# A change to a kernel

A Trainium2 kernel in raw Bass. Each change is traced through the code before it is run; then its result is given, and at the end why.

## The kernel

This version passes the check below. Parts that the changes do not touch are left out, as marked.

~~~python
from contextlib import ExitStack
import concourse.bass as bass
from concourse import mybir
F32 = mybir.dt.float32
BF16 = mybir.dt.bfloat16
I32 = mybir.dt.int32
ALU = mybir.AluOpType
ACT = mybir.ActivationFunctionType
AX_X = mybir.AxisListType.X
P = 128
ROUND = 12582912.0
def xattn_ffn_kernel(
# ... lines 13 to 16 left out
):
    B, L, D = x.shape
    T = ctx_1024.shape[1]
    KC = D // P
    TC = 3
    TP = T // TC
# ... lines 23 to 34 left out
    HID = L1_ffn_w1.shape[0]
    HC = HID // P
# ... lines 37 to 39 left out
    NT = B * L // P
    NCH = 4
    CH = NT // NCH
    assert TP * TC == T and KS + 3 <= P and NG % 2 == 0 and B % 2 == 0
    assert NT * P == B * L and CH * NCH == NT and NT % 2 == 0
# ... lines 45 to 49 left out
    with ExitStack() as ctx:
        def alloc(stack, name, shape, dt=F32):
            return stack.enter_context(nc.sbuf_tensor(name, shape, dt))
        def sb(name, shape, dt=F32):
            return alloc(ctx, name, shape, dt)
        def sem(name):
            return ctx.enter_context(nc.semaphore(name))
        xs = sb("x_stream", [L, B, D])
        v_all = sb("v_all", [P, B * TC * D])
        v_view = v_all[:, :].rearrange("p (b n) -> p b n", b=B)
        ident = sb("ident", [P, P])
# ... lines 61 to 86 left out
        w2T = eb("w2T", [P, HC, D], BF16)
# ... lines 88 to 101 left out
        cnat = [b1(f"cnat{i}", [TP, TC, D]) for i in range(2)]
# ... lines 103 to 109 left out
        prT = b1("prT", [TP, TC, L])
# ... lines 111 to 153 left out
        vaug = [b3(f"vaug{i}", [TP, TC, H * VW + VPAD]) for i in range(3)]
# ... lines 155 to 160 left out
        xt4 = alloc(s4, "x_tiles", [P, NT, D])
# ... lines 162 to 183 left out
        rw1 = stage(HC * D, HC, D)
        rw2 = stage(KC * HID, KC, HID)
        wjunk = stage(HC * D)
# ... lines 187 to 195 left out
        assert at[0] <= B * TC * D
        at[0] = 0
        yt4 = stage(NT * D, NT, D)
        n2_bc = stage(HID)
        w1T4 = stage(KC * HID // 2).bitcast(BF16).rearrange("p (k n) -> p k n", k=KC)
        w2T4 = stage(HC * D // 2).bitcast(BF16).rearrange("p (c n) -> p c n", c=HC)
        xq4 = [stage(D) for _ in range(2)]
        xqT = stage(KC * P // 2).bitcast(BF16).rearrange("p (k l) -> p k l", k=KC)
        th, uh, gh, hq4 = ([stage(HID) for _ in range(2)] for _ in range(4))
        sq4 = stage(HID)
        hqT = stage(HC * P // 2).bitcast(BF16).rearrange("p (c l) -> p c l", c=HC)
        ot4 = [stage(D) for _ in range(2)]
        am4 = [stage(16) for _ in range(2)]
        assert at[0] <= B * TC * D
        bank = ctx.enter_context(nc.psum_tensor("bank", [P, 8, 512], F32))
        def banks(i, n):
            return bank[:, i:i + n, :].rearrange("p a b -> p (a b)")
        KT1 = bank[:, 0:2, 0:T]
        XT1 = bank[:, 2, 0:KC * L].rearrange("p (k l) -> p k l", k=KC)
        QT1 = bank[:, 2, KC * L:2 * KC * L].rearrange("p (k l) -> p k l", k=KC)
        S1 = bank[0:L, 3, 0:T]
        V1 = banks(4, 2)[0:TP, 0:TC * D]
        PT1 = bank[0:TP, 6, 0:TC * L].rearrange("p (c l) -> p c l", c=TC)
        AT1 = bank[:, 7, 0:KC * L].rearrange("p (k l) -> p k l", k=KC)
        O1 = bank[0:L, 7, KC * L:KC * L + D]
        LIN = [banks(4 * s, 2)[0:L, :].rearrange("p (t d) -> p t d", t=GB) for s in range(2)]
        YT = [bank[:, 4 * s + 2:4 * s + 4, 0:GN] for s in range(2)]
        LINQ = [bank[:, 4 * s:4 * s + 2, 0:GN] for s in range(2)]
        A3 = [bank[:, i, 0:T] for i in range(3)]
        B3 = [bank[:, 3 + i, 0:4 * L] for i in range(3)]
        PV3 = bank[:, 6, 0:HQ * L].rearrange("p (g l) -> p g l", g=HQ)
        F3 = bank[0:L, 7, :].rearrange("p (g n) -> p g n", g=HQ)
        OT3 = bank[:, 7, 0:KC * L].rearrange("p (k l) -> p k l", k=KC)
# ... lines 229 to 235 stand in the diff
        W_SUMS = W_DEQ
        def sems(names):
            return [sem(n) for n in names.split()]
        (attn1_w_loaded, x_loaded, attn2_w_loaded, ffn1_q_loaded, ffn1_small_loaded,
         broadcasts_loaded, ffn2_w_loaded) = sems(
            "attn1_w_loaded x_loaded attn2_w_loaded ffn1_q_loaded ffn1_small_loaded "
            "broadcasts_loaded ffn2_w_loaded")
        (identity_made, weight_job_made, weight_job_copied, bk_spread, deq_made, abs_w_summed,
         ternary_w_made, dve_setup_steps, bias_parts_made, bias_parts_in_place, x_stats_made,
         pool_setup_steps) = sems(
            "identity_made weight_job_made weight_job_copied bk_spread deq_made abs_w_summed "
# ... lines 247 to 297 left out
        (x_stored, y_stored, y_tiles_in, x_tiles_in, ternary_w_stored, ffn2_weights_in, ffn2_constants_made,
         y_made, x_factor_steps, x_rounded, x_int_turned, x_intT_ready, hidden_made, relu_made,
         squares_made, activation_made, hidden_weighted, square_sum_made, hidden_root_steps,
         hidden_factor_steps, hidden_factor_made, hidden_rounded, hidden_int_turned, hidden_intT_ready,
         ffn2_out_made, result_made) = sems(
            "x_stored y_stored y_tiles_in x_tiles_in ternary_w_stored ffn2_weights_in ffn2_constants_made "
            "y_made x_factor_steps x_rounded x_int_turned x_intT_ready hidden_made relu_made "
            "squares_made activation_made hidden_weighted square_sum_made hidden_root_steps "
            "hidden_factor_steps hidden_factor_made hidden_rounded hidden_int_turned hidden_intT_ready "
            "ffn2_out_made result_made")
        out_stored = [sem(f"out_stored{i}") for i in range(2)]
        def row(b):
            return bass.ds(b, 1)
        def apart(eng, passed):
            eng.sem_inc(passed, 1)
        def over_groups(eng, step):
            step(0, 0, 0)
            step(1, 1, 0)
            with eng.Fori(1, NG // 2 - 1) as i:
# ... lines 317 to 320 left out
        def over_batches(eng, step, tail=0):
            step(0, 0, 0)
            step(1, 1, 0)
            with eng.Fori(0, (B - 2 - tail) // 2) as i:
# ... lines 325 to 328 left out
        def over_thirds(eng, step):
            turns = (B - 3) // 3
            step(0, 0, 0)
            with eng.Fori(0, turns) as i:
# ... lines 333 to 337 left out
        def over_tiles(eng, step, head, tail):
            for i in range(head):
                step(i, i % 2, i // 2)
            with eng.Fori(0, (NT - head - tail) // 2) as i:
                step(2 * i + head, 0, i + head // 2)
                step(2 * i + head + 1, 1, i + head // 2)
            for i in range(NT - tail, NT):
                step(i, i % 2, i // 2)
        block = ctx.enter_context(nc.Block())
        @block.sync
        def _(sp):
# ... lines 349 to 384 left out
            def load_ctx(b, par, n):
                if not isinstance(b, int) or b >= 2:
                    sp.wait_ge(attn1_attended, b - 1)
                sp.dma_start(cnat[par][:, :, :],
                             ctx_1024[row(b)].rearrange("o (c p) d -> p (o c) d", p=TP)).then_inc(ctx_in[par], 16)
# ... lines 390 to 398 left out
            def store_k(b, par, n):
                sp.wait_ge(k_part3_made, b + 1)
                for s in range(3):
                    for c in range(KC):
                        sp.dma_start(kd[row(b), s, :, c * H8:(c + 1) * H8].rearrange("o d h t -> (o d) h t"),
                                     kp[par][:, s, c]).then_inc(k_stored[par], 16)
            with sp.Fori(0, (B - 2) // 2) as i:
# ... lines 406 to 415 left out
            with sp.Fori(0, NG // 2) as i:
# ... lines 417 to 427 left out
            def load_half(b, par, half):
                heads = slice(half * H8, (half + 1) * H8)
                at_row = 0
                for part, reps in ((0, 3), (1, 2), (2, 1)):
                    n = reps * DH
                    one = kd[row(b), part, :, heads].rearrange("o d h t -> (o d) (h t)")
# ... lines 434 to 436 left out
                    sp.dma_start(qs[par][at_row:at_row + n, half * H8 * L:(half + 1) * H8 * L],
                                 qd[0:parts, row(b), half].rearrange("s o d h l -> d (s o) (h l)")).then_inc(half_in[half][par], 16)
# ... lines 439 to 446 left out
            def store_x(b):
                sp.wait_ge(x_after_attn2, b + 1)
                apart(sp, passed_sp)
                if not isinstance(b, int) or b >= 1:
                    sp.wait_ge(x_stored, 16 * b)
                apart(sp, passed_sp)
                sp.dma_start(xd[row(b)].rearrange("o l d -> l (o d)"),
                             xs[:, row(b), :].rearrange("p o d -> p (o d)")).then_inc(x_stored, 16)
            def store_y(b):
                sp.wait_ge(y_made, b + 1)
                apart(sp, passed_sp)
                sp.dma_start(yd[row(b)].rearrange("o l d -> l (o d)"),
                             xs[:, row(b), :].rearrange("p o d -> p (o d)")).then_inc(y_stored, 16)
            def tiles_of(rows_dram, c):
                flat = rows_dram.rearrange("b l d -> (b l) d")
                return flat[c * CH * P:(c + 1) * CH * P].rearrange("(i p) d -> p i d", p=P)
            def load_y(c, stored):
                assert (c + 1) * CH * P <= stored * L
                sp.wait_ge(y_stored, 16 * stored)
                if c >= 1:
                    sp.wait_ge(y_tiles_in, 16 * c)
                sp.dma_start(yt4[:, c * CH:(c + 1) * CH, :], tiles_of(yd, c)).then_inc(y_tiles_in, 16)
            sp.wait_ge(q_stored[0], 96)
            for half in range(2):
                load_half(0, 0, half)
            for s in range(2):
                sp.wait_ge(q_stored[s], 96 * (NG // 2))
            everywhere_late(n1_bc[:, :], L1_ffn_norm1_w, D)
            for half in range(2):
                load_half(1, 1, half)
            rows_m(0, 0)
            for half in range(2):
# ... lines 479 to 488 stand in the diff
                if not isinstance(b, int) or b < B - 1:
                    rows_m(b + 1, (par + 1) % 3)
# ... lines 491 to 496 stand in the diff
                    sp.wait_ge(ffn2_weights_in, 16)
                    everywhere_late(n2_bc, L1_ffn_norm2_w, HID)
                    sp.dma_start(w1T4.rearrange("p k n -> p (k n)"), wd[0]).then_inc(ffn2_weights_in, 16)
                    sp.dma_start(w2T4.rearrange("p c n -> p (c n)"), wd[1]).then_inc(ffn2_weights_in, 16)
            for b in range(4):
                moves(b, b % 3)
            turns = (B - 3) // 3 - 1
            with sp.Fori(0, turns) as i:
                moves(3 * i + 4, 1)
# ... lines 506 to 509 left out
            store_y(B - 2)
            store_x(B - 1)
            sp.wait_ge(values_weighed, 12 * B)
            sp.wait_ge(x_stored, 16 * B)
            for c in range(NCH):
                sp.dma_start(xt4[:, c * CH:(c + 1) * CH, :], tiles_of(xd, c)).then_inc(x_tiles_in, 16)
            store_y(B - 1)
            load_y(NCH - 1, B)
            out_tiles = out.rearrange("b l d -> (b l) d").rearrange("(i p) d -> i p d", p=P)
            def store_out(i, par, n):
                sp.wait_ge(result_made, i + 1)
                apart(sp, passed_sp)
                sp.dma_start(out_tiles[row(i)].rearrange("o p d -> p (o d)"), ot4[par]).then_inc(out_stored[par], 16)
            over_tiles(sp, store_out, 2, 2)
            for par in range(2):
                sp.wait_ge(out_stored[par], 16 * (NT // 2))
        @block.gpsimd
        def _(pool):
            pool.memset(ident[:, :], 0.0).then_inc(pool_setup_steps, 1)
# ... lines 529 to 536 left out
            pool.affine_select(out=ident[:, :], in_=ident[:, :], compare_op=ALU.not_equal, fill=1.0,
                               base=0, pattern=[[-1, P]], channel_multiplier=1).then_inc(pool_setup_steps, 1)
            pool.wait_ge(pool_setup_steps, 5)
            pool.tensor_copy(identb[:, :], ident[:, :]).then_inc(identity_made, 1)
# ... lines 541 to 549 left out
            def norm_x(b, par, n):
# ... lines 551 to 556 left out
                pool.tensor_tensor(xr[:, :], xs[:, row(b), :].rearrange("p o d -> p (o d)"),
                                   rs1[:, row(b)].broadcast_to([L, D]), ALU.mult).then_inc(attn1_x_scaled, 1)
                pool.wait_ge(attn1_x_scaled, b + 1)
                pool.tensor_tensor(xn[par][:, :], xr[:, :], nmr1[:, row(b)].broadcast_to([L, D]),
                                   ALU.add).then_inc(attn1_x_normed, 1)
                pool.tensor_tensor(xbv[par][:, :], xs[:, row(b), :].rearrange("p o d -> p (o d)"),
# ... lines 563 to 573 left out
            def root2(b):
                pool.wait_ge(ffn1_row_stats, 3 * b + 3)
                pool.tensor_tensor(nmr1[:, row(b)], mvx[:, row(b), 1], epsc[0:L, 0:1], ALU.add).then_inc(ffn1_row_roots, 1)
                pool.wait_ge(ffn1_row_roots, b + 1)
                pool.tensor_tensor(rs1[:, row(b)], nmr1[:, row(b)], mhalf[0:L, 0:1], ALU.pow)
# ... lines 579 to 603 left out
            def roots(i, more):
                for k in range(NBLK):
# ... lines 606 to 608 left out
                    elif more:
# ... lines 610 to 613 left out
            with pool.Fori(0, NG // 2 - 1) as i:
# ... lines 615 to 617 left out
            def lay_v(b, par, n):
                if not isinstance(b, int) or b >= 3:
                    pool.wait_ge(values_weighed, 12 * (b - 2))
                pool.tensor_copy(vaug[par][:, :, 0:H * VW].rearrange("p c (h w) -> p c h w", w=VW)[:, :, :, 0:DH],
                                 v_view[0:TP, row(b), :].rearrange("p o (c h w) -> p (o c) h w", c=TC, w=DH)
                                 ).then_inc(v_laid_out, 1)
                x_row = xs[:, row(b), :].rearrange("p o d -> p (o d)")
                pool.tensor_tensor(x_row, x_row, bout_bc[0:L, :], ALU.add).then_inc(x_plus_bout_made, 1)
            def factors4(b):
# ... lines 627 to 632 left out
                v, at = mv4[:, row(b), 1], row(b)
# ... lines 634 to 642 left out
                link(pool.tensor_tensor(rr4[:, at], mv4[:, row(b), 0], rs4[:, at], ALU.mult))
            def norm_y(b):
                x_row = xs[:, row(b), :].rearrange("p o d -> p (o d)")
                pool.wait_ge(x_stored, 16 * (b + 1))
                apart(pool, passed_pool)
                pool.tensor_tensor(x_row, x_row, rs4[:, row(b)].broadcast_to([L, D]), ALU.mult).then_inc(ffn2_row_factor_steps, 1)
                pool.wait_ge(ffn2_row_factor_steps, 10 * b + 9)
                apart(pool, passed_pool)
                pool.tensor_tensor(x_row, x_row, rr4[:, row(b)].broadcast_to([L, D]), ALU.subtract).then_inc(ffn2_row_factor_steps, 1)
# ... lines 652 to 674 left out
            with pool.Fori(0, (B - 3) // 3) as i:
# ... lines 676 to 689 left out
            def root_h(i, par):
                pool.wait_ge(square_sum_made, i + 1)
                apart(pool, passed_pool)
                pool.tensor_scalar(am4[par][:, 4:5], am4[par][:, 3:4], 1.0 / HID, RMS_EPS, ALU.mult, ALU.add).then_inc(hidden_root_steps, 1)
                pool.wait_ge(hidden_root_steps, 2 * i + 1)
                pool.tensor_tensor(am4[par][:, 5:6], am4[par][:, 4:5], mhalf[:, 0:1], ALU.pow).then_inc(hidden_root_steps, 1)
            def step4(i, par, n):
                weigh_h(i, par)
                root_h(i, par)
            pool.wait_ge(ffn2_weights_in, 64)
            over_tiles(pool, step4, 2, 2)
        @block.scalar
        def _(act):
            job = [0]
            def leave(dst, src, bias=None):
                act.wait_ge(weight_job_made, job[0] + 1)
                if bias is None:
                    act.activation(dst, src, ACT.Copy).then_inc(weight_job_copied, 1)
                else:
                    act.activation(dst, src, ACT.Copy, bias=bias).then_inc(weight_job_copied, 1)
                job[0] += 1
            def jb():
                return bank[:, job[0] % 8, :]
# ... lines 713 to 729 left out
            for k in range(KC):
                for half in range(2):
                    leave(w1T[:, k, half * 512:(half + 1) * 512], jb(), bias=-ROUND)
            for c in range(0, HC, 2):
                leave(w2T[:, c:c + 2, :], jb().rearrange("p (k d) -> p k d", k=2), bias=-ROUND)
            stage_end(act, "act", 1)
            def att_out(b, par):
                act.wait_ge(attn1_attended, b + 1)
                act.activation(atT[:, :, :], AT1, ACT.Copy).then_inc(attn1_attended_copied, 1)
            def step1(b, par, n):
                act.wait_ge(attn1_inputs_turned, b + 1)
                act.activation(ctxT[:, 1, :], KT1[:, 1, :], ACT.Copy).then_inc(ctxT_half1_ready, 1)
# ... lines 742 to 744 left out
                act.activation(pr[:, :], S1, ACT.Exp, bias=ebias[:, :], accum_out=psum_row[:, :]).then_inc(attn1_probs_made, 1)
# ... lines 746 to 748 left out
                act.activation(kp[par][:, 0], KT1, ACT.Copy).then_inc(k_part1_made, 1)
                act.wait_ge(next_v_made, b + 1)
                act.activation(v_view[0:TP, row(b), :].rearrange("p o n -> p (o n)"), V1, ACT.Copy).then_inc(next_v_copied, 1)
# ... lines 752 to 754 left out
            def plain(i, s):
                act.wait_ge(rows_turned[s], 4 * i + 1)
                act.activation(hT[s][:, :, :], YT[s], ACT.Copy).then_inc(features_ready[s], 1)
            def gelu(i, k, s):
                act.wait_ge(rows_turned[s], 4 * i + k + 2)
                for c in range(KC):
                    last = act.activation(yT[s][:, c, :], YT[s][:, c, :], ACT.Gelu,
                                          bias=bcol[:, k, c:c + 1], scale=gcol[:, k, c:c + 1])
                last.then_inc(features_ready[s], 1)
            def turn2(i, more):
                for k in range(NBLK):
# ... lines 766 to 768 left out
                    elif more:
# ... lines 770 to 775 left out
            with act.Fori(0, NG // 2 - 1) as i:
                turn2(i, True)
            turn2(NG // 2 - 1, False)
            def rows_out(e, s):
                act.wait_ge(q_rows_turned, e + 1)
                act.activation(yT[s][:, :, :], YT[s], ACT.Copy).then_inc(q_features_ready, 1)
            def q_one(e, s, n):
# ... lines 783 to 785 left out
                act.activation(qp[s][:, 0], LINQ[s], ACT.Copy, scale=DH ** -0.5).then_inc(q_parts12_made, 1)
            def q_two(e, s):
                act.wait_ge(q_rest_part3_made, 2 * e + 1)
                act.activation(qp[s][:, 1], qr[:, :, :], ACT.Copy).then_inc(q_parts12_made, 1)
# ... lines 790 to 802 left out
            def pv_out(b):
                act.wait_ge(values_weighed, 12 * b + 12)
                act.activation(pvs[:, :, :], PV3, ACT.Copy).then_inc(weighed_copied, 1)
            def o_out(b):
                act.wait_ge(heads_turned, b + 1)
                act.activation(oT[:, :, :], OT3, ACT.Copy).then_inc(headsT_ready, 1)
            def m_out(b):
                act.wait_ge(minus_max_turned, b + 1)
                act.activation(mrow[:, :], M3, ACT.Copy).then_inc(minus_max_rows_ready, 1)
            def step3(b, par, n):
                if not isinstance(b, int) or b >= 1:
                    pv_out(b - 1)
                for u in range(12):
                    exps(b, u)
                    if u == 3 and (not isinstance(b, int) or b >= 1):
                        o_out(b - 1)
                    if u == 10 and (not isinstance(b, int) or b < B - 1):
                        m_out(b + 1)
            def xq_out(i):
                act.wait_ge(x_int_turned, i + 1)
                act.activation(xqT, XT4, ACT.Copy, bias=-ROUND).then_inc(x_intT_ready, 1)
            m_out(0)
            over_thirds(act, step3)
            pv_out(B - 1)
            xq_out(0)
            o_out(B - 1)
            def relu(i, par):
                if not isinstance(i, int) or i >= 2:
                    act.wait_ge(hidden_weighted, i - 1)
                act.wait_ge(hidden_made, i + 1)
                act.activation(th[par], H4[par], ACT.Relu, scale=am4[par][:, 8:9]).then_inc(relu_made, 1)
            def square(i, par):
                if not isinstance(i, int) or i >= 2:
                    act.wait_ge(activation_made, i - 1)
                act.wait_ge(relu_made, i + 1)
                act.activation(uh[par], th[par], ACT.Square).then_inc(squares_made, 1)
            def squares(i, par):
                if not isinstance(i, int) or i >= 2:
                    act.wait_ge(hidden_root_steps, 2 * i - 2)
                act.wait_ge(squares_made, i + 1)
                act.activation(sq4, uh[par], ACT.Square, scale=k4[:, 0:1], bias=abi[:, :],
                               accum_out=am4[par][:, 3:4]).then_inc(square_sum_made, 1)
            def hq_out(i):
# ... lines 846 to 860 stand in the diff
            def link(ins):
                chain[0] += 1
                ins.then_inc(dve_setup_steps, 1)
                dve.wait_ge(dve_setup_steps, chain[0])
            dve.wait_ge(attn1_w_loaded, 80)
            for k in range(KC):
                last = dve.tensor_copy(bk_bc[:, k, :], bkc[:, k:k + 1].broadcast_to([P, P]))
            last.then_inc(bk_spread, 1)
            dve.wait_ge(x_loaded, 64)
            for b in range(B):
# ... lines 871 to 891 left out
            dve.tensor_scalar(wmean[:, :], bank[:, W_SUMS % 8, 0:2], 1.0 / (HID * D), Q_EPS,
# ... lines 893 to 895 left out
            for j, w in enumerate((rw1, rw2)):
                w = w.rearrange("p k d -> p (k d)")
                link(dve.tensor_scalar(w, w, wscale[:, j:j + 1], ROUND, ALU.mult, ALU.add))
                dve.tensor_scalar(w, w, ROUND + 1.0, ROUND - 1.0, ALU.min, ALU.max).then_inc(ternary_w_made, 1)
            for i in range(NLIN):
                dve.wait_ge(weight_job_made, W_DEQ + i + 1)
                dve.wait_ge(weight_job_copied, W_DEQ - NLIN + i + 1)
                dve.tensor_tensor(wffT[:, i], bank[:, (W_DEQ + i) % 8, :].rearrange("p (k d) -> p k d", k=KC),
                                  wffT[:, i], ALU.add).then_inc(adapter_added, 1)
            stage_end(dve, "dve", 1)
            def x2(b, par):
# ... lines 907 to 909 left out
                dve.scalar_tensor_tensor(xs[:, row(b), :].rearrange("p o d -> p (o d)"), O1, rinv[:, :],
                                         xbv[par][:, :], ALU.mult, ALU.add).then_inc(x_after_attn1, 1)
            def stats2(b):
                dve.wait_ge(x_after_attn1, b + 1)
                apart(dve, passed_dve)
                dve.bn_stats(bsx[:, :], xs[:, row(b), :].rearrange("p o d -> p (o d)")).then_inc(ffn1_row_stats, 1)
# ... lines 916 to 919 left out
            def keep2(b):
                dve.wait_ge(ffn1_row_stats, 3 * b + 2)
                dve.tensor_copy(mvx[:, row(b), :].rearrange("p o d -> p (o d)"), mvb[:, :]).then_inc(ffn1_row_stats, 1)
# ... lines 923 to 970 left out
            def norm_group(s, first):
                for t in range(GB):
                    b = first + t
                    last = dve.tensor_scalar(yn[s][:, t, :], xs[:, row(b), :].rearrange("p o d -> p (o d)"),
                                             mvx[:, row(b), 0:1].rearrange("p o d -> p (o d)"), rs1[:, row(b)],
# ... lines 976 to 1008 left out
            def keep(i, s):
                dve.wait_ge(x_after_ffn1[s], i + 1)
                apart(dve, passed_dve)
                for t in range(GB):
                    dve.bn_stats(bs2[s][:, t, :], xs[:, row((2 * i + s) * GB + t), :].rearrange("p o d -> p (o d)")).then_inc(lin_stats[s], 1)
# ... lines 1014 to 1017 left out
            def turn2(i, more):
                for k in range(NBLK):
# ... lines 1020 to 1023 left out
                    else:
                        x3(i, 0)
                        if more:
                            norm_rows(i + 1, 1)
                    residual(i, k, 1)
                    if k == NBLK - 2 and more:
                        norm_rows(i + 1, 0)
                keep(i, 0)
                if more:
                    stats_lin(i + 1, 0, 0)
                x3(i, 1)
                if more:
# ... lines 1036 to 1040 left out
            with dve.Fori(0, NG // 2 - 1) as i:
# ... lines 1042 to 1087 left out
            def x4(b):
                dve.wait_ge(attn2_out_made, b + 1)
                dve.wait_ge(x_plus_bout_made, b + 1)
                x_row = xs[:, row(b), :].rearrange("p o d -> p (o d)")
                dve.tensor_tensor(x_row, O3, x_row, ALU.add).then_inc(x_after_attn2, 1)
            def stats4(b):
                dve.wait_ge(x_after_attn2, b + 1)
                apart(dve, passed_dve)
                dve.bn_stats(bs3[:, :], xs[:, row(b), :].rearrange("p o d -> p (o d)")).then_inc(ffn2_row_stats, 1)
# ... lines 1097 to 1100 left out
            def keep4(b):
                dve.wait_ge(ffn2_row_stats, 3 * b + 2)
                dve.tensor_copy(mv4[:, row(b), :].rearrange("p o d -> p (o d)"), mv3[:, :]).then_inc(ffn2_row_stats, 1)
# ... lines 1104 to 1129 left out
            def max_x(i, par):
                dve.tensor_reduce(am4[par][:, 0:1], yt4[:, row(i), :].rearrange("p o d -> p (o d)"), AX_X, ALU.max,
                                  apply_absolute_value=True).then_inc(x_factor_steps, 1)
            def factor_x(i, par):
                dve.wait_ge(x_factor_steps, 3 * i + 1)
                if not isinstance(i, int) or i >= 2:
                    dve.wait_ge(relu_made, i - 1)
                dve.tensor_scalar(am4[par][:, 8:9], am4[par][:, 0:1], Q_EPS, 1.0 / 127.0, ALU.max, ALU.mult).then_inc(x_factor_steps, 1)
            def inverse_x(i, par):
                dve.wait_ge(x_factor_steps, 3 * i + 2)
                dve.reciprocal(am4[par][:, 1:2], am4[par][:, 8:9]).then_inc(x_factor_steps, 1)
            def round_x(i, par):
                dve.wait_ge(x_factor_steps, 3 * i + 3)
                if not isinstance(i, int) or i >= 2:
                    dve.wait_ge(x_int_turned, i - 1)
                dve.tensor_scalar(xq4[par], yt4[:, row(i), :].rearrange("p o d -> p (o d)"), am4[par][:, 1:2], ROUND,
                                  ALU.mult, ALU.add).then_inc(x_rounded, 1)
            def activate(i, par):
                dve.wait_ge(squares_made, i + 1)
                dve.tensor_scalar(th[par], uh[par], k4[:, 0:1], abi[:, :],
                                  ALU.mult, ALU.add).then_inc(activation_made, 1)
            def max_h(i, par):
                dve.wait_ge(hidden_weighted, i + 1)
                dve.tensor_reduce(am4[par][:, 9:10], gh[par], AX_X, ALU.max, apply_absolute_value=True).then_inc(hidden_factor_steps, 1)
            def factor_h(i, par):
                a = am4[par]
                dve.wait_ge(hidden_factor_steps, 4 * i + 1)
                dve.wait_ge(hidden_root_steps, 2 * i + 2)
                dve.tensor_scalar(a[:, 10:11], a[:, 9:10], a[:, 5:6], Q_EPS, ALU.mult, ALU.max).then_inc(hidden_factor_steps, 1)
            def inverse_h(i, par):
                dve.wait_ge(hidden_factor_steps, 4 * i + 2)
                dve.reciprocal(am4[par][:, 12:13], am4[par][:, 10:11]).then_inc(hidden_factor_steps, 1)
            def scale_h(i, par):
                a = am4[par]
                dve.wait_ge(hidden_factor_steps, 4 * i + 3)
                dve.tensor_scalar(a[:, 6:7], a[:, 12:13], a[:, 5:6], 127.0, ALU.mult, ALU.mult).then_inc(hidden_factor_made, 1)
            def out_factor(i, par):
                dve.tensor_scalar(am4[par][:, 7:8], am4[par][:, 10:11], k4[:, 1:2], None, ALU.mult).then_inc(hidden_factor_steps, 1)
            def round_h(i, par):
                dve.wait_ge(hidden_factor_made, i + 1)
                if not isinstance(i, int) or i >= 2:
                    dve.wait_ge(hidden_int_turned, i - 1)
                dve.tensor_scalar(hq4[par], gh[par], am4[par][:, 6:7], ROUND, ALU.mult, ALU.add).then_inc(hidden_rounded, 1)
            def result(i, par, n):
                dve.wait_ge(ffn2_out_made, i + 1)
# ... lines 1175 to 1209 stand in the diff
                inverse_x(i, i)
                round_x(i, i)
            norm_o(B - 1)
            x4(B - 1)
# ... lines 1214 to 1241 stand in the diff
            job = [0]
            def jb():
                if job[0] >= 8:
                    pe.wait_ge(weight_job_copied, job[0] - 7)
                return bank[:, job[0] % 8, :]
            def done(ins):
                ins.then_inc(weight_job_made, 1)
                job[0] += 1
            def over_rows(o, lhs, rhs):
                for k in range(KC):
                    last = mm(o, lhs(k), rhs(k), start=(k == 0), stop=(k == KC - 1))
# ... lines 1253 to 1268 left out
            def transposed(w):
                o = jb()
                for k in range(KC):
                    for m in range(KC):
                        last = pe.transpose(o[:, k * D + m * P:k * D + (m + 1) * P], w[:, m, k * P:(k + 1) * P], ident[:, :])
# ... lines 1274 to 1281 left out
            for i in range(0, NLIN, 2):
                o = jb()
                for j in range(2):
                    for m in range(KC):
                        last = pe.transpose(o[0:R, j * D + m * P:j * D + (m + 1) * P], rlb[:, i + j, m, :], ident[:, :])
                done(last)
            lora_jobs = job[0]
            for i in range(NLIN):
                o = jb()
                pe.wait_ge(weight_job_copied, lora_jobs)
                for k in range(KC):
                    last = mm(o[:, k * D:(k + 1) * D], rla[0:R, i, k * P:(k + 1) * P], lbT[0:R, i, :],
# ... lines 1294 to 1296 left out
            assert job[0] == W_SUMS
            pe.wait_ge(abs_w_summed, 2)
            mm(o[:, 0:2], onesf, wabs, start=True, stop=True).then_inc(abs_w_total_made, 1)
            pe.wait_ge(abs_w_mean_made, 1)
            for i in range(NLIN):
                o = jb()
                pe.wait_ge(deq_made, i + 1)
                for k in range(KC):
                    for m in range(KC):
                        last = pe.transpose(o[:, k * D + m * P:k * D + (m + 1) * P], deq[:, i, m, k * P:(k + 1) * P], ident[:, :])
                done(last)
            pe.wait_ge(ternary_w_made, 1)
            for k in range(KC):
                for half in range(2):
                    o = jb()
                    for m in range(4):
                        last = pe.transpose(o[:, m * P:(m + 1) * P], rw1[:, half * 4 + m, k * P:(k + 1) * P], ident[:, :])
                    done(last)
            pe.wait_ge(ternary_w_made, 2)
            for c in range(0, HC, 2):
                o = jb()
                for j in range(2):
                    for m in range(KC):
                        last = pe.transpose(o[:, j * D + m * P:j * D + (m + 1) * P], rw2[:, m, (c + j) * P:(c + j + 1) * P], ident[:, :])
                done(last)
            stage_end(pe, "pe", 1)
            def turn_in(b, par, n):
# ... lines 1324 to 1326 left out
                for k in range(KC):
                    for c in range(TC):
                        pe.transpose(KT1[:, k, c * TP:(c + 1) * TP], cnat[par][:, c, k * P:(k + 1) * P], ident[0:TP, 0:TP])
                pe.wait_ge(attn1_x_normed, b + 1)
                for k in range(KC):
                    last = pe.transpose(XT1[:, k, :], xn[par][:, k * P:(k + 1) * P], ident[0:L, 0:L])
                last.then_inc(attn1_inputs_turned, 1)
            def attend(b, par):
                pe.wait_ge(attn1_probsT_copied, b + 1)
                for k in range(KC):
                    for c in range(TC):
                        last = mm(AT1[:, k, :], cnat[par][:, c, k * P:(k + 1) * P], prT[:, c, :],
                                  start=(c == 0), stop=(c == TC - 1))
# ... lines 1340 to 1345 left out
            def step1(b, par, n):
# ... lines 1347 to 1365 left out
                for c in range(TC):
# ... lines 1367 to 1369 left out
                for c in range(TC):
                    last = pe.transpose(PT1[:, c, :], pr[:, c * TP:(c + 1) * TP], ident[0:L, 0:L])
# ... lines 1372 to 1376 left out
            def turned(s):
                for c in range(KC):
                    for t in range(GB):
                        last = pe.transpose(YT[s][:, c, t * L:(t + 1) * L], yn[s][:, t, c * P:(c + 1) * P], ident[0:L, 0:L])
# ... lines 1381 to 1384 left out
            def first_linear(i, k, s):
# ... lines 1386 to 1391 left out
                for t in range(GB):
                    mm(LIN[s][:, t, :], ones3[:, :], b1parts[:, k, :], start=True, stop=False)
                    for c in range(KC):
                        last = mm(LIN[s][:, t, :], hT[s][:, c, t * L:(t + 1) * L], wffT[:, 2 * k, c, :],
# ... lines 1396 to 1402 left out
            def turn_back(i, s):
                pe.wait_ge(residual_added[s], 3 * i + NBLK)
                for t in range(GB):
                    for c in range(KC):
                        last = pe.transpose(LIN[s][:, t, c * P:(c + 1) * P], hT[s][:, c, t * L:(t + 1) * L], ident[:, :])
                last.then_inc(turned_back[s], 1)
            def turn2(i, more):
                for k in range(NBLK):
# ... lines 1411 to 1415 left out
                    else:
                        turn_back(i, 0)
                        if more:
# ... lines 1419 to 1423 left out
                if more:
                    first_linear(i + 1, 0, 0)
                turn_back(i, 1)
                if more:
# ... lines 1428 to 1435 left out
            with pe.Fori(0, NG // 2 - 1) as i:
# ... lines 1437 to 1455 left out
            def scores_for_max(b, par, n, h):
# ... lines 1457 to 1465 left out
                mm(A3[h % 3], qs[par][0:KS, h * L:h * L + P], ks[par][0:KS, h * T:(h + 1) * T],
# ... lines 1467 to 1470 left out
            def scores(b, par, g, c):
# ... lines 1472 to 1476 left out
                for j in range(4):
                    h = 4 * g + j
                    last = mm(B3[c][:, j * L:(j + 1) * L], ks[par][:, h * T + c * TP:h * T + c * TP + P],
                              qs[par][:, h * L:(h + 1) * L], start=True, stop=True)
                last.then_inc(shifted_scores_made, 1)
            def weigh(b, par, g, c):
                u = 3 * g + c
                if u == 0:
                    pe.wait_ge(v_laid_out, b + 1)
                    if not isinstance(b, int) or b >= 1:
                        pe.wait_ge(weighed_copied, b)
                pe.wait_ge(probs_made, 12 * b + u + 1)
                for j in range(4):
                    h = 4 * g + j
                    last = mm(PV3[32 * j:32 * j + 32, g, :], vaug[par][:, c, h * VW:h * VW + 32],
                              pT[:, u % 4, j * L:(j + 1) * L], start=(c == 0), stop=(c == TC - 1),
                              tile_position=(0, 32 * j))
                last.then_inc(values_weighed, 1)
            def fin_rows(b):
# ... lines 1496 to 1499 left out
                for g in range(HQ):
                    last = pe.transpose(F3[:, g, :], pvs[:, g, :], ident[:, :])
                last.then_inc(weighed_turned, 1)
            def fin_turn(b):
                pe.wait_ge(heads_normed, b + 1)
                for k in range(KC):
                    last = pe.transpose(OT3[:, k, :], on[:, k * P:(k + 1) * P], ident[0:L, 0:L])
# ... lines 1507 to 1510 left out
            def step3(b, par, n):
                later = not isinstance(b, int) or b >= 1
                heads = [(b + 1, (par + 1) % 3, n + (par == 2), h) for h in range(AHEAD, H)]
                if isinstance(b, int) and b == B - 1:
                    heads = []
                if not isinstance(b, int) or b < B - 2:
                    heads += [(b + 2, (par + 2) % 3, n + (par >= 1), h) for h in range(AHEAD)]
                for g in range(HQ + 1):
                    for c in range(TC):
                        if g < HQ:
# ... lines 1521 to 1528 stand in the diff
                            fin_turn(b - 1)
                        if later and (g, c) == (1, 2):
                            fin_project(b - 1)
                        if (g, c) == (3, 1) and (not isinstance(b, int) or b < B - 1):
                            turn_m(b + 1)
                if heads:
                    scores_for_max(*heads.pop(0))
            for h in range(H):
                scores_for_max(0, 0, 0, h)
            turn_m(0)
            for h in range(AHEAD):
                scores_for_max(1, 1, 0, h)
            def in_turn(i, par):
                pe.wait_ge(x_rounded, i + 1)
                for k in range(KC):
                    last = pe.transpose(XT4[:, k, :], xq4[par][:, k * P:(k + 1) * P], ident[:, :])
                last.then_inc(x_int_turned, 1)
            def in_product(i, par):
                pe.wait_ge(x_intT_ready, i + 1)
                if not isinstance(i, int) or i >= 2:
                    pe.wait_ge(relu_made, i - 1)
                for half in range(2):
                    last = over_rows(H4[par][:, half * 512:(half + 1) * 512], lambda k: xqT[:, k, :],
                                     lambda k: w1T4[:, k, half * 512:(half + 1) * 512])
                last.then_inc(hidden_made, 1)
            def out_turn(i, par):
                pe.wait_ge(hidden_rounded, i + 1)
# ... lines 1556 to 1575 stand in the diff
            pe.wait_ge(probs_made, 12 * B)
            pe.wait_ge(ffn2_weights_in, 64)
            in_turn(0, 0)
            in_product(0, 0)
# ... lines 1580 to 1588 stand in the diff
        'L1_ffn_w1', 'L1_ffn_act_scale', 'L1_ffn_act_bias', 'L1_ffn_norm2_w', 'L1_ffn_w2']
def kernel(**inputs):
    import numpy as _np
    import concourse.bacc as _bacc
    from concourse import mybir as _mybir
    from concourse.bass_utils import run_bass_kernel_spmd as _run
    nc = _bacc.Bacc("TRN2", target_bir_lowering=False, num_devices=1)
    arrays, args = {}, []
    for name in _INS:
        a = _np.ascontiguousarray(inputs[name])
# ... lines 1599 to 1605 left out
~~~

## The check

Each version is built for the chip and then run in the instruction-level simulator with its race detector on. The run must end, and the outputs must be finite and agree with the reference within bounds. A version can fail by a data race, a semaphore race, a deadlock, NaN or inf, wrong values, a read of memory that it has not written, or a refusal by the build. The simulator fills memory that was never written with NaN and refuses most reads of bytes that still belong to an earlier tile.

## Change 1, to the kernel above

~~~diff
--- before.py
+++ after.py
@@ -229,7 +229,7 @@
         O3 = bank[0:L, 7, 256:256 + D]
         M3 = bank[0:6 * H, 7, 0:L // 2].bitcast(BF16)
         XT4 = bank[:, 0, 0:KC * P].rearrange("p (k l) -> p k l", k=KC)
-        Y4 = bank[:, 1, 0:D]
+        Y4 = [bank[:, 1, i * D:(i + 1) * D] for i in range(2)]
         H4 = [banks(2 + 2 * i, 2) for i in range(2)]
         HT4 = bank[:, 6:8, 0:4 * P]
         W_DEQ = 9 + NLIN // 2 + NLIN
@@ -479,10 +479,6 @@
                 load_half(2, 2, half)
             def moves(b, par):
                 more = not isinstance(b, int) or b < B - 3
-                if not isinstance(b, int) or b >= 2:
-                    store_y(b - 2)
-                if not isinstance(b, int) or b >= 1:
-                    store_x(b - 1)
                 if more:
                     sp.wait_ge(shifted_scores_made, 12 * b + 6)
                     load_half(b + 3, par, 0)
@@ -491,6 +487,10 @@
                 if more:
                     sp.wait_ge(shifted_scores_made, 12 * b + 12)
                     load_half(b + 3, par, 1)
+                if not isinstance(b, int) or b >= 2:
+                    store_y(b - 2)
+                if not isinstance(b, int) or b >= 1:
+                    store_x(b - 1)
                 if isinstance(b, int) and b >= B - 3:
                     load_y(b - (B - 3), b - 1)
                 if isinstance(b, int) and b == B - 2:
@@ -846,15 +846,21 @@
                 act.wait_ge(hidden_int_turned, i + 1)
                 act.activation(hqT.rearrange("p (a c) l -> p a (c l)", a=2), HT4, ACT.Copy, bias=-ROUND).then_inc(hidden_intT_ready, 1)
             def step4(i, par, n):
-                relu(i, par)
+                if not isinstance(i, int) or i >= 2:
+                    hq_out(i - 2)
+                if not isinstance(i, int) or i < NT - 2:
+                    xq_out(i + 2)
+                if not isinstance(i, int) or i < NT:
+                    squares(i, par)
                 if not isinstance(i, int) or i < NT - 1:
-                    xq_out(i + 1)
-                square(i, par)
-                squares(i, par)
-                if not isinstance(i, int) or i >= 1:
-                    hq_out(i - 1)
-            over_tiles(act, step4, 2, 2)
-            hq_out(NT - 1)
+                    relu(i + 1, 1 - par)
+                    square(i + 1, 1 - par)
+            relu(0, 0)
+            xq_out(1)
+            square(0, 0)
+            over_tiles(act, step4, 4, 4)
+            step4(NT, 0, NT // 2)
+            step4(NT + 1, 1, NT // 2)
         @block.vector
         def _(dve):
             chain = [0]
@@ -1175,35 +1181,34 @@
                 dve.wait_ge(hidden_factor_steps, 4 * i + 4)
                 if not isinstance(i, int) or i >= 2:
                     dve.wait_ge(out_stored[par], 16 * n)
-                dve.scalar_tensor_tensor(ot4[par], Y4, am4[par][:, 7:8], xt4[:, row(i), :].rearrange("p o d -> p (o d)"),
+                dve.scalar_tensor_tensor(ot4[par], Y4[par], am4[par][:, 7:8], xt4[:, row(i), :].rearrange("p o d -> p (o d)"),
                                          ALU.mult, ALU.add).then_inc(result_made, 1)
             def step4(i, par, n):
-                past = not isinstance(i, int) or i >= 1
-                more = not isinstance(i, int) or i < NT - 2
+                last = isinstance(i, int) and i >= NT
+                past = not isinstance(i, int) or 1 <= i <= NT
+                more = not isinstance(i, int) or i < NT - 3
+                if not last:
+                    activate(i, par)
+                if not isinstance(i, int) or i < NT - 2:
+                    round_x(i + 2, par)
+                if not isinstance(i, int) or i >= 3:
+                    result(i - 3, 1 - par, n - 2 + par)
                 if past:
                     max_h(i - 1, 1 - par)
-                if more:
-                    max_x(i + 2, par)
-                if past:
                     factor_h(i - 1, 1 - par)
                 if more:
-                    factor_x(i + 2, par)
+                    max_x(i + 3, 1 - par)
                 if past:
                     inverse_h(i - 1, 1 - par)
-                if more:
-                    inverse_x(i + 2, par)
-                if past:
                     scale_h(i - 1, 1 - par)
                     out_factor(i - 1, 1 - par)
                     round_h(i - 1, 1 - par)
-                activate(i, par)
                 if more:
-                    round_x(i + 2, par)
-                if not isinstance(i, int) or i >= 2:
-                    result(i - 2, par, n - 1)
+                    factor_x(i + 3, 1 - par)
+                    inverse_x(i + 3, 1 - par)
             over_thirds(dve, step3)
             dve.wait_ge(ffn2_constants_made, 3)
-            dve.wait_ge(y_tiles_in, 16 * (NCH - 1))
+            dve.wait_ge(y_tiles_in, 16)
             for i in range(2):
                 max_x(i, i)
                 factor_x(i, i)
@@ -1214,28 +1219,26 @@
             stats4(B - 1)
             aggregate4(B - 1)
             keep4(B - 1)
-            late = (NT // NCH) * (NCH - 1) - 2
-            late -= late % 2
-            for i in range(2):
+            max_x(2, 0)
+            factor_x(2, 0)
+            inverse_x(2, 0)
+            late = CH * (NCH - 1) - 3
+            assert late % 2 == 0
+            for i in range(4):
+                if i == 2:
+                    dve.wait_ge(y_tiles_in, 16 * (NCH - 1))
+                if i == 3:
+                    dve.wait_ge(x_tiles_in, 16 * NCH)
                 step4(i, i % 2, i // 2)
-            dve.wait_ge(x_tiles_in, 16 * NCH)
-            with dve.Fori(0, (late - 2) // 2) as i:
-                step4(2 * i + 2, 0, i + 1)
-                step4(2 * i + 3, 1, i + 1)
+            with dve.Fori(0, (late - 4) // 2) as i:
+                step4(2 * i + 4, 0, i + 2)
+                step4(2 * i + 5, 1, i + 2)
             dve.wait_ge(y_tiles_in, 16 * NCH)
-            with dve.Fori(0, (NT - 2 - late) // 2) as i:
+            with dve.Fori(0, (NT - 4 - late) // 2) as i:
                 step4(2 * i + late, 0, i + late // 2)
                 step4(2 * i + late + 1, 1, i + late // 2)
-            for i in range(NT - 2, NT):
+            for i in range(NT - 4, NT + 3):
                 step4(i, i % 2, i // 2)
-            max_h(NT - 1, 1)
-            factor_h(NT - 1, 1)
-            inverse_h(NT - 1, 1)
-            scale_h(NT - 1, 1)
-            out_factor(NT - 1, 1)
-            round_h(NT - 1, 1)
-            result(NT - 2, 0, NT // 2 - 1)
-            result(NT - 1, 1, NT // 2 - 1)
         @block.tensor
         def _(pe):
             mm = pe.matmul
@@ -1521,8 +1524,10 @@
                             scores(b, par, g, c)
                         if heads:
                             scores_for_max(*heads.pop(0))
-                        if g > 0:
-                            weigh(b, par, g - 1, c)
+                        u = TC * g + c
+                        if u >= 4 and u % 2 == 0:
+                            weigh(b, par, (u - 4) // TC, (u - 4) % TC)
+                            weigh(b, par, (u - 3) // TC, (u - 3) % TC)
                         if later and (g, c) == (0, 1):
                             fin_rows(b - 1)
                         if later and (g, c) == (1, 0):
@@ -1556,20 +1561,24 @@
                 for c in range(HC):
                     last = pe.transpose(HT4[:, c // 4, (c % 4) * P:(c % 4 + 1) * P], hq4[par][:, c * P:(c + 1) * P], ident[:, :])
                 last.then_inc(hidden_int_turned, 1)
-            def out_product(i):
+            def out_product(i, par):
                 pe.wait_ge(hidden_intT_ready, i + 1)
-                if not isinstance(i, int) or i >= 1:
-                    pe.wait_ge(result_made, i)
+                if not isinstance(i, int) or i >= 2:
+                    pe.wait_ge(result_made, i - 1)
                 for c in range(HC):
-                    last = mm(Y4, hqT[:, c, :], w2T4[:, c, :], start=(c == 0), stop=(c == HC - 1))
+                    last = mm(Y4[par], hqT[:, c, :], w2T4[:, c, :], start=(c == 0), stop=(c == HC - 1))
                 last.then_inc(ffn2_out_made, 1)
             def step4(i, par, n):
-                if not isinstance(i, int) or i < NT - 1:
-                    in_turn(i + 1, 1 - par)
-                    in_product(i + 1, 1 - par)
-                if not isinstance(i, int) or i >= 1:
-                    out_turn(i - 1, 1 - par)
-                    out_product(i - 1)
+                past = not isinstance(i, int) or i >= 2
+                more = not isinstance(i, int) or i < NT - 2
+                if past:
+                    out_turn(i - 2, par)
+                if more:
+                    in_turn(i + 2, par)
+                if past:
+                    out_product(i - 2, par)
+                if more:
+                    in_product(i + 2, par)
             over_thirds(pe, step3)
             fin_rows(B - 1)
             pe.wait_ge(head_max_taken, 16 * B)
@@ -1580,9 +1589,11 @@
             fin_turn(B - 1)
             fin_project(B - 1)
             pe.wait_ge(x_after_attn2, B)
-            over_tiles(pe, step4, 2, 2)
-            out_turn(NT - 1, 1)
-            out_product(NT - 1)
+            in_turn(1, 1)
+            in_product(1, 1)
+            over_tiles(pe, step4, 4, 4)
+            step4(NT, 0, NT // 2)
+            step4(NT + 1, 1, NT // 2)
 _INS = ['x', 'ctx_1024', 'L0_xattn_Wq', 'L0_xattn_bq', 'L0_xattn_Wk', 'L0_xattn_bk', 'L0_xattn_Wv', 'L0_xattn_bv',
         'L0_ffn_qweights', 'L0_ffn_scales', 'L0_ffn_biases', 'L0_ffn_lora_a', 'L0_ffn_lora_b', 'L0_ffn_ln_gamma',
         'L0_ffn_ln_beta', 'L1_xattn_w_q', 'L1_xattn_w_kv', 'L1_xattn_w_out', 'L1_xattn_b_out', 'L1_ffn_norm1_w',
~~~

### Trace

1. The hunks, in order.
- H1: `Y4` becomes two views, `bank[:, 1, i * D:(i + 1) * D]`, both in PSUM bank 1.
- H2, H3: in SP's `moves`, `store_y(b - 2)` and `store_x(b - 1)` move behind the two `load_half` calls; semaphores `y_made`, `x_after_attn2`, `x_stored`, `y_stored`.
- H4: ScalarE `step4` becomes `hq_out(i - 2)`, `xq_out(i + 2)`, `squares(i)`, `relu(i + 1)`, `square(i + 1)`; prologue `relu(0)`, `xq_out(1)`, `square(0)`; head and tail 4, two extra steps.
- H5: VectorE `result` reads `Y4[par]`; `step4` becomes `activate(i)`, `round_x(i + 2)`, `result(i - 3)`, the h chain of `i - 1`, the x factors of `i + 3`; first `y_tiles_in` wait drops to 16.
- H6: VectorE prologue adds the x factors of tile 2; new `late`, loops and waits.
- H7: PE `weigh` is issued in pairs at even `u >= 4`.
- H8: `out_product(i, par)` writes `Y4[par]` and waits `result_made >= i - 1`; PE `step4` works on `i - 2` and `i + 2`.
- H9: PE prologue adds `in_turn(1, 1)`, `in_product(1, 1)`; two extra steps.

2. Shapes. `o[:, k * D + m * P:...]` fills one 512-column bank with KC·D columns and KC = D / 128, and `leave` views a bank as `k=2`, so D = 256. `Y4[0]` is columns 0 to 255 and `Y4[1]` columns 256 to 511 of bank 1, on all 128 partitions. Both fit. B, L and NT are not printed.

3. H7. Units are u = 3g + c with `12 * b` per batch, so HQ = 4 and u runs 0 to 14. At u = 4, 6, 8, 10, 12, 14 the pairs (0,1), (2,3), ... (10,11) are weighed: twelve units, in the old order. Does `pT[:, u % 4]` with four slots deadlock? `scores` of unit 4 is issued before `weigh` of unit 0 at the same u, and an `exps` of unit 4 needing weigh 0 finds it issued next, needing only `probs_made` of unit 0. The waits inside `scores` and `exps` are left out, so this is taken no further.

4. H2, H3. `moves(b)` now waits `shifted_scores_made >= 12b + 12` before `store_y(b - 2)` and `store_x(b - 1)`. Each store keeps its own waits. `load_y(c, b - 1)` waits `y_stored >= 16 * (b - 1)`, and `store_y(b - 2)`, the (b − 1)-th store, still stands above it. Pool's `norm_y(b - 1)` starts later; its order against `lay_v` lies in lines left out.

5. Deadlock in the last stage, by hand. PE: prologue in_turn/in_product 0 and 1; step 0: in_turn(2), in_product(2); step 2: out_turn(0), in_turn(4), out_product(0), in_product(4). ScalarE: xq_out(0), relu(0), xq_out(1), square(0); step 0: xq_out(2), squares(0), relu(1), square(1). VectorE step 0: activate(0), round_x(2), x factors of 3.
- in_turn(2) needs round_x(2), behind activate(0), which needs square(0): all in prologues. It is met.
- in_product(2) needs xq_out(2) and `relu_made >= 1`. Met.
- `factor_x(3)` needs `relu_made >= 2`: relu(1) in ScalarE step 0, behind xq_out(2), which needs in_turn(2) and through it round_x(2), earlier in VectorE step 0. Met.
- General step i: out_turn(i − 2) needs round_h(i − 2) from VectorE step i − 1; out_product(i − 2) needs result(i − 4) from step i − 1; result(i − 3) in VectorE step i needs out_product from PE step i − 1. No cycle appears.
- The last: VectorE step NT + 2 gives result(NT − 1), PE step NT + 1 gives out_product(NT − 1, 1). Counts match.

6. Single buffers. `XT4`: in_turn(i + 2) follows in_product(i + 1), which waited `x_intT_ready >= i + 2`. `xqT`: xq_out(i + 2) waits in_turn(i + 2), a matmul issued after in_product(i + 1); the Trainium skill, "TensorE: Matmul & The Clock Gate", states that matmuls complete in program order. `HT4` and `hqT` close the same way through `hidden_intT_ready` and `hidden_int_turned`. `H4[par]`: in_product(i + 2) waits `relu_made >= i + 1`. These close.

7. Scalars in `am4`. Column 8 of tile 2 is written after `relu_made >= 1`. Column 7: result(i − 3) reads `am4[1 - par]`, and out_factor(i − 1) rewrites it later in the same VectorE step, behind max_h and factor_h with their waits; a same-engine write after read. `out_stored` count: result(j) with j = i − 3 gets n − 2 + par; i = 5 gives j = 2, n = 2, par = 1, value 1 = j // 2; i = 6 gives j = 3, 3 − 2 + 0 = 1. Correct. Tiles: max_x(2) needs CH ≥ 3 under `y_tiles_in >= 16`; step late − 1 reads tile 3·CH − 1, the last of chunk 2. `late % 2 == 0` needs CH odd; the old `late -= late % 2` suggests an odd value did occur, which CH odd gives (3·CH − 2 odd). CH itself is not printed.

8. Bank 1. Before the change, `pe.wait_ge(result_made, i)` held out_product(i) until result(i − 1) had read `Y4`. Now the wait is `result_made >= i - 1`, which covers only result(i − 2). Is out_product(j + 1), writing `Y4[1 - par]`, ordered against result(j), reading `Y4[par]`?
- First case, j = 0: result(0) stands in VectorE step 3, after activate(3) and round_x(5), waiting `ffn2_out_made >= 1`. out_product(1, 1) stands in PE step 3. As i = 1 < 2 it takes no `result_made` wait.
- What PE has waited on by then: out_turn(1) needs `hidden_rounded >= 2`, round_h(1), VectorE step 2. in_turn(5) needs `x_rounded >= 6`, round_x(5), which is issued just before result(0) in VectorE step 3. `hidden_intT_ready >= 2` is hq_out(1), the first instruction of ScalarE step 3; ScalarE's earlier waits on VectorE (`hidden_root_steps`, `activation_made`) reach tiles 0 and below at step 2, all ahead of result(0).
- So nothing makes out_product(1) follow result(0). The reverse fails too: result(0) waits only for `ffn2_out_made >= 1`, not 2.
- Middle trip: PE step i, out_product(i − 2) waits result(i − 4); result(i − 3) follows round_x(i + 2), the latest VectorE point PE observes. The same gap on every tile.
- Last: out_product(NT − 1, 1) waits `result_made >= NT - 2`, result(NT − 3), and is open against result(NT − 2).
The bytes are disjoint, but both are bank 1 on all four quadrants. The Trainium skill, "PSUM — Partial Sum Buffer", states that a TensorE write and a VectorE read in one bank and quadrant collide even at disjoint columns, with an error status and mostly wrong read data, and that PSUM is to be guarded by bank. The timing is close as well: round_x(i + 2) releases both sides.

9. Accumulation bits. `start=(c == 0)` on out_product(j + 1) clears the bits of the whole bank, not the data; the group of tile j has already ended, so the sums in `Y4[par]` stay.

10. Weighing. No deadlock or count mismatch shows in the printed lines. The parity assert rests on an unprinted CH and probably holds. The firm finding is step 8: a TensorE write and a VectorE read of bank 1 with no semaphore path between them, first at out_product(1) against result(0). The forecast is a data race in the form of a PSUM bank conflict.

Verdict before the run: it fails with a data race (chance of passing: 22 in 100).

### Result

The version failed with a data race.

~~~text
PsumBankConflict: PSUM bank conflict (core 0): PE WRITE(bank) and the earlier DVE READ(bank) both use PSUM bank 1, partitions 0-31, and nothing orders them: the earlier instruction is DVE instruction #2023 and engine PE is only synchronized with DVE instructions through #2022.
Prior Instruction I-5039 : DVE TensorScalarPtr wait:S[hidden_factor_steps]>=4 out=[dt.float32@v_all_set+20608:[[24576, 128], [1, 256]]] in=[dt.float32@bank_set+512:[[4096, 128], [1, 256]], dt.float32@v_all_set+21127:[[24576, 128], [1, 1]], dt.float32@x_tiles_set:[[7168, 128], [1, 256]]] op0=AluOpType.mult reverse0=False op1=AluOpType.add reverse1=False apply_transpose=False is_tensor_scalar_addr=False is_scalar_tensor_tensor=True is_tensor_tensor_scan=False negate_second_output=False  update:S[result_made]++1
Current Instruction I-8088 :  PE Matmult wait:S[hidden_intT_ready]>=2 out=[dt.float32@bank_set+768:[[4096, 128], [1, 256]]] in=[dt.bfloat16@v_all_set+18432:[[49152, 128], [1, 256]], dt.bfloat16@v_all_set+40192:[[49152, 128], [1, 128]]] start_tensor_calc=True stop_tensor_calc=False tile_size=(128, 128) tile_position=(0, 0) 
~~~

## Trying a fix

Step 8 found this fault. I-8088 is its `out_product(1, 1)` (`hidden_intT_ready` at 2, `bank_set+768`), I-5039 its `result(0)` at `bank_set+512`. DVE #2022, the last point PE knows, is `round_x(5)`. The previous tile's `result` must be awaited.

~~~diff
--- before.py
+++ after.py
@@ -1564,6 +1564,6 @@
             def out_product(i, par):
                 pe.wait_ge(hidden_intT_ready, i + 1)
-                if not isinstance(i, int) or i >= 2:
-                    pe.wait_ge(result_made, i - 1)
+                if not isinstance(i, int) or i >= 1:
+                    pe.wait_ge(result_made, i)
                 for c in range(HC):
                     last = mm(Y4[par], hqT[:, c, :], w2T4[:, c, :], start=(c == 0), stop=(c == HC - 1))
~~~

`out_product(j)` now follows `result(j - 1)`, from tile 1 to NT − 1, so bank 1 has one user at a time. PE step i needs `result(i - 3)` of VectorE step i, which needs `out_product(i - 3)` of PE step i − 1 and `activate(i)`, fed by `in_product(i)` of PE step i − 2; no cycle appears. Later tiles and the tail have not been run yet, and CH and left-out waits leave some risk. Chance of passing: 86 in 100.

The patched version passed the check.

The run confirms that `result_made >= i` from tile 1 on orders the two users of bank 1, and that later tiles and the tail end without a fault; the patched version was not run on a chip. The patch cures the fault. It gives up the overlap of `out_product(j)` with `result(j - 1)`, so the halves of `Y4` no longer double-buffer. All eight banks are taken, so separate banks would need a new layout.

## Why change 1 failed

The rule, from the message and the Trainium skill, "PSUM — Partial Sum Buffer": two engines in one bank and quadrant must be ordered, even at disjoint columns. By that page a chip on which the two overlap raises a collision error and the read mostly returns wrong data (not run). Before the change, `pe.wait_ge(result_made, i)` held each write behind the previous read.

The trace in hindsight. Step 8 decided it. One sentence there is false: "waits on VectorE (`hidden_root_steps`, `activation_made`) reach tiles 0 and below". `hidden_root_steps` is incremented by Pool, and `square(3)` in ScalarE step 2 waits `activation_made >= 2`, tile 1; still ahead of `result(0)`.

Step 7 guessed CH odd. The `x_tiles` row of 7168 gives NT = 28, CH = 7, `late` = 18, so the assert holds. Step 7 checked only `max_x(2)` under `y_tiles_in >= 16`; `max_x(4)` also runs there, needing CH ≥ 5, which 7 meets. Steps 3 and 4 rested on left-out lines; the patched version keeps those edits and passed with them. Step 3's "needing only `probs_made` of unit 0" is false: at `u == 0`, `weigh` also waits `v_laid_out >= b + 1` and, from batch 1 on, `weighed_copied >= b`; the run shows no deadlock from them. Step 4 states the wait on `shifted_scores_made >= 12b + 12` for every `b`, but it is taken only under `more`. Step 5's "all in prologues" is false: `activate(0)` and `round_x(2)` stand in VectorE step 0, and only `square(0)` is in a prologue; the wait is still met.

To carry over. When a PSUM output is double-buffered and the writer's wait is loosened by one tile, check whether the two halves lie in different banks or different quadrants. If they share a bank and quadrant, each access by one engine to one half must be ordered, before or after, against each access by another engine to the other half.
